# A change to a kernel

A Trainium2 kernel in raw Bass for eight cores. Each change is traced through the code before it is run; then its result is given, and at the end why.

## The inputs

From the reference program:

~~~python
kernel_name = 'mk_vit_tower_d1_tok_img2048_r4_9c4b92'
~~~

The reference program's inputs, by name, type and shape, before any split over the cores:

~~~text
x: float32 [16, 192, 64, 2]
L0_tok_log_dt: float32 [192]
L0_tok_B_ri: float32 [192, 64, 2]
L0_tok_inv_A_real: float32 [192, 64]
L0_tok_A_imag: float32 [192, 64]
L0_attn_qk_w: float32 [512, 512]
L0_attn_vg_w: float32 [1024, 512]
L0_attn_o_w: float32 [512, 512]
L0_attn_a_w: float32 [16, 512]
L0_attn_b_w: float32 [16, 512]
L0_attn_b_bias: float32 [16]
L0_attn_beta_bias: float32 [16]
L0_attn_A_log: float32 [16]
L0_attn_dt_bias: float32 [16]
L0_attn_q_conv_w: float32 [256, 1, 4]
L0_attn_k_conv_w: float32 [256, 1, 4]
L0_attn_v_conv_w: float32 [512, 1, 4]
L0_ffn_gate_up_packed: int32 [2816, 64]
L0_ffn_gate_up_scales: float16 [4, 2816]
L0_ffn_down_packed: int32 [512, 176]
L0_ffn_down_scales: float16 [11, 512]
~~~

## The kernel

This version passes the check below. Parts that the changes do not touch are left out, as marked.

~~~python
import math
from contextlib import ExitStack
import concourse.bass as bass
from concourse import mybir
F32 = mybir.dt.float32
F16 = mybir.dt.float16
F8 = mybir.dt.float8e4
I32 = mybir.dt.int32
ALU = mybir.AluOpType
ACT = mybir.ActivationFunctionType
X = mybir.AxisListType.X
CORES = 8
P = 128
B = 2
T = 192
C = 512
N = 64
H, DK, DV = 16, 16, 32
TC = P // B
NCH = T // TC
SUB = 16
NS = TC // SUB
HH, H8 = 2, 8
U = B * HH
KC = C // P
TAPS = 4
HIST = TAPS - 1
NM = 8
FF = 1408
KF = FF // P
DOWN_FIRST = 6
FG = 2 * FF
NA, NB = 16, 32
HT = T // 2
TP = 16
PC = TC // (2 * TP)
R_POWERS = ((1, 2), (2, 4), (3, 8), (4, 16))
L_POWERS = ((5, 1), (6, 2), (7, 4), (8, 8))
DVE_LEFTS = (1,)
SAMPLES = U * NS
PAIR, COLS = 2 * SUB, 3 * 2 * SUB
# ... lines 42 to 54 left out
UP_PIECES = 4
# ... lines 56 to 65 left out
CODE_LOADS = [10] * UP_PIECES + [9] + [2] * (KF - DOWN_TILES)
# ... lines 67 to 75 left out
def program(nc, ins, out):
    ctx = ExitStack()
    def sb(name, shape, dt=F32):
        return ctx.enter_context(nc.sbuf_tensor(name, shape, dt))
    def sem(name):
        return ctx.enter_context(nc.semaphore(name))
    def dram(name, shape):
        return nc.dram_tensor(name, shape, F32, kind="Internal").ap()
    with ctx:
        names = {"ident": P, "pairs": 2, "by_head": SPAN, "by_row": 4 * SPAN, "lower": 2 * SUB * SUB, "taps": NM * TAPS, "pair_bias": 3}
        consts = sb("consts", [P, sum(names.values())])
        ident, pairs, by_head, by_row, lower, taps, pair_bias = (
            consts[:, a - w:a] for a, w in ((sum(list(names.values())[:n + 1]), w) for n, w in enumerate(names.values())))
# ... lines 89 to 91 left out
        shift = sb("shift", [P, 2], I32)
        decay_rate = sb("decay_rate", [P, 1])
        wqkv, wg, wo = sb("wqkv", [P, KC, 2 * C]), sb("wg", [P, KC, C]), sb("wo", [P, KC, C])
        wab = sb("wab", [P, KC, 2 * H])
        wgu, wdn = sb("wgu", [P, KC, FG]), sb("wdn", [P, KF, C])
        work = sb("work", [P, KF * P + 4 * P + KC * P])
        hid = work[:, 0:KF * P].rearrange("p (m r) -> p m r", r=P)
        sg = work[:, KF * P:(KF + 4) * P].rearrange("p (k n) -> p k n", k=2)
# ... lines 100 to 107 stand in the diff
        stat = sb("stat", [P, NCH, 2, 16])
        cb, cv = sb("cb", [P, NM, B, HIST + TC]), sb("cv", [P, NM, P])
        ee, yy = sb("ee", [P, C]), sb("yy", [P, C])
        gate = sb("gate", [P, KC, P])
        arena = sb("arena", [P, SAMPLES * COLS + SAMPLES * 2 * PAIR])
        tpk = arena[:, 0:SAMPLES * COLS].rearrange("p (n x) -> p n x", x=COLS)
        kksb = arena[:, SAMPLES * COLS:].rearrange("p (n x) -> p n x", x=2 * PAIR)
        kq = sb("kq", [P, 2, SAMPLES, 2, PAIR])
        kt = sb("kt", [P, SAMPLES, PAIR])
        vt, vsb = sb("vt", [P, SAMPLES, DV]), sb("vsb", [P, 2, SAMPLES, DV])
        zz = sb("zz", [P, 2, SAMPLES, 2 * PAIR])
        kkp, zp = sb("kkp", [P, SUB, PAIR]), sb("zp", [P, 4, SUB])
        inv, inv_t = sb("inv", [P, 2, SUB]), sb("inv_t", [P, 2, SUB])
        mask_q = sb("mask_q", [P, SUB, SUB])
        gw = sb("gw", [P, 12, SUB])
        gp = sb("gp", [P, 2, 2 * SUB])
        dec = sb("dec", [P, SUB, SUB])
        am, tm = sb("am", [P, 17 * SUB]), sb("tm", [P, 17 * SUB])
        xm, prod = sb("xm", [P, 64]), ee
        zsb = am[0:2 * H, 0:P]
        pz = sb("pz", [P, SUB, PZ])
        pzh = sb("pzh", [P, 2, SAMPLES, PZ])
        state, carry, rr = sb("state", [P, U, DV]), sb("carry", [P, 3, U, DV]), sb("rr", [P, U, DV])
        osb, norms = sb("osb", [P, SAMPLES, DV]), sb("norms", [P, 3, SAMPLES])
# ... lines 132 to 135 left out
        xri = arena[:, 2120:2120 + 4 * HT].rearrange("p (r t b) -> p r t b", r=2, b=B)
        flat = wdn[:].rearrange("p k n -> p (k n)")
        def cut(q):
            k = q % 2
            if q < UP_PIECES:
                width, nib = UPW, flat[:, 3 * UPW + k * UPW:3 * UPW + (k + 1) * UPW]
# ... lines 142 to 148 stand in the diff
        ps = ctx.enter_context(nc.psum_tensor("ps", [P, 8, 512], F32))
        hd = dram("h_scratch", (NCH, TC, NA, B, NB))
        kkd = dram("kk_scratch", (NCH, SAMPLES, H8 // 2, SUB, 2, PAIR))
        pzd = dram("pz_scratch", (NCH, P, SUB, PZ))
        block = ctx.enter_context(nc.Block())
        def sems(prefix, names):
            return [sem(prefix + n) for n in names.split()]
# ... lines 156 to 162 stand in the diff
        l_sq, l_sum, l_in = sems("l_", "sq sum in")
        k_bd, k_gram, k_sb, k_out, k_in, k_t = sems("k_", "bd gram sb out in t")
        v_sb = sem("v_sb")
        p_z, p_e, p_one, p_ln, p_dif, p_dec, p_mask, p_pz, p_out, p_in = sems("p_", "z e one ln dif dec mask pz out in")
        r_sol, r_key, r_z, r_zp, r_ks, r_r, r_zk, r_s, r_o = sems("r_", "sol key z zp ks r zk s o")
        o_sq, o_on, o_g, o_att, o_res = sems("o_", "sq on g att res")
        f_xn, f_xTp, f_xT, f_gu, f_sg, f_hid, f_y, f_sy, f_res, f_out = sems("f_", "xn xTp xT gu sg hid y sy res out")
        dve_done, pool_done = sem("dve_done"), sem("pool_done")
        N_CONST = 2
        def sp_order(made, fetch, load, evacuate, pairwise, invert, samplewise, down):
# ... lines 173 to 176 left out
            made(0)
            fetch(0)
            evacuate(0)
# ... lines 180 to 183 left out
            made(1)
            invert(0)
            samplewise(0)
            fetch(1)
            load(4)
            evacuate(1)
            pairwise(1)
            made(2)
            fetch(2)
            invert(1)
            samplewise(1)
            evacuate(2)
# ... lines 196 to 198 left out
            down(0)
            down(1)
            down(2)
        def dve_order(rights, lefts, codes, normalise, take, decays, growth, spans, masks, flip, invert, start, resid, renew, output, gated, attend, hidden, down):
# ... lines 203 to 207 left out
            normalise(0)
            codes(1)
            rights(2)
            take(0, 0)
            decays(0)
            rights(3)
            growth(0)
            flip(0)
            spans(0)
            masks(0)
            take(0, 1)
            rights(4)
            invert(0)
            codes(6)
            codes(2)
            resid(0, 0)
            start(0)
            normalise(1)
            rights(5)
            renew(0, 0)
            resid(0, 1)
            renew(0, 1)
            resid(0, 2)
            renew(0, 2)
            resid(0, 3)
            renew(0, 3)
            codes(7)
            output(0)
            gated(0)
            decays(1)
            take(1, 0)
            growth(1)
            attend(0)
            codes(3)
            spans(1)
# ... lines 243 to 249 left out
            take(1, 1)
            hidden(0, 4)
            start(1)
            normalise(2)
            resid(1, 0)
# ... lines 255 to 257 left out
            resid(1, 1)
            take(2, 0)
            renew(1, 1)
            resid(1, 2)
            renew(1, 2)
            resid(1, 3)
# ... lines 264 to 281 left out
            resid(2, 1)
            renew(2, 1)
            hidden(1, 3)
            resid(2, 2)
            renew(2, 2)
            resid(2, 3)
            renew(2, 3)
            output(2)
# ... lines 290 to 292 left out
            attend(2)
            hidden(2, 0)
            hidden(2, 1)
            down(1)
# ... lines 297 to 300 left out
            down(2)
        def pool_order(lefts, codes):
# ... lines 303 to 307 left out
            lefts(3)
            codes(6)
            lefts(4)
            lefts(5)
            codes(2)
# ... lines 313 to 321 stand in the diff
            fetch(0)
            normalise(0)
# ... lines 324 to 330 stand in the diff
            take(0, 1)
            decays(0)
            growth(0)
            half(2)
            sums(0)
# ... lines 336 to 345 stand in the diff
            start(0, 0)
            start(0, 1)
            half(4)
# ... lines 349 to 355 stand in the diff
            take(1, 1)
            act_qk(1)
            growth(1)
            expand(1)
            opened(1)
            attend(0)
            evacuate(1, 0)
            half(5)
            rotate(0)
            evacuate(1, 1)
            sums(1)
            spans(1)
# ... lines 368 to 372 left out
            act_v(1)
            solve(1)
            hidden(0, 5)
            start(1, 0)
            normalise(2)
            start(1, 1)
            turn(2)
            gates(2)
            take(2, 0)
            spread(2)
            act_qk(2)
            take(2, 1)
            expand(2)
            sums(2)
            decays(2)
            growth(2)
            output(1)
            evacuate(2, 0)
            spans(2)
            evacuate(2, 1)
            down(0)
            attend(1)
            rotate(1)
            hidden(1, 0)
            opened(2)
            hidden(1, 1)
            act_v(2)
            solve(2)
# ... lines 401 to 404 left out
            output(2)
            hidden(1, 4)
            hidden(1, 5)
            attend(2)
            rotate(2)
            down(1)
# ... lines 411 to 416 left out
            down(2)
        def pe_order(tok, normalise, project, ab, spread, opened, sums, gram, start, keys, parts, attend, rotate, hidden, down_first, down, warm):
            tok(0)
            tok(1)
            normalise(0)
            project(0, 0)
            ab(0)
            spread(0)
            project(0, 1)
            tok(2)
            keys(0, 0)
            sums(0)
            opened(0)
            gram(0)
            tok(3)
            start(0, 0)
            start(0, 1)
            tok(4)
            normalise(1)
            parts(0, 0)
            keys(0, 1)
            parts(0, 1)
            ab(1)
            keys(0, 2)
            parts(0, 2)
            keys(0, 3)
            parts(0, 3)
            project(1, 0)
            spread(1)
            project(1, 1)
            tok(5)
            attend(0)
            sums(1)
            opened(1)
            gram(1)
            rotate(0)
            hidden(0, 0)
            hidden(0, 1)
            keys(1, 0)
# ... lines 456 to 461 left out
            normalise(2)
# ... lines 463 to 465 left out
            keys(1, 1)
            spread(2)
            project(2, 1)
            parts(1, 1)
            sums(2)
            keys(1, 2)
# ... lines 472 to 488 left out
            keys(2, 1)
            parts(2, 1)
            keys(2, 2)
            parts(2, 2)
            hidden(1, 4)
            keys(2, 3)
# ... lines 495 to 497 left out
            attend(2)
            down(1)
            rotate(2)
# ... lines 501 to 507 left out
            down(2)
        def counted(order, names):
            before, passed = {}, dict.fromkeys(names, 0)
            def noting(name):
                def piece(*at_):
                    before[(name, *at_)] = dict(passed)
                    passed[name] += 1
                return piece
# ... lines 516 to 522 stand in the diff
            scale = cut(q)[1]
            if q < UP_PIECES:
                sides = lambda a: a.rearrange("p (a n) -> p a n", a=2)
                return [(sides(wgu[:, k, :])[:, :, q * UP_HALF:(q + 1) * UP_HALF], sides(value[:, k:4 * UPW:4]), sides(scale)) for k in range(KC)]
            if q == UP_PIECES:
                odd = cut(q)[0].bitcast(F8)
                return [(wdn[:, k, :], (odd if k % 2 else value)[:, k // 2:4 * C:4], scale) for k in range(DOWN_TILES)]
            return [(wdn[:, DOWN_TILES + q - UP_PIECES - 1, :], value[:, 3:4 * C:4], scale)]
        def decoded_before(engine, q):
            passed = DECODE[:DECODE.index(q) + 1]
            engine.wait_ge(dve_decoded, sum(DVE_TILES[p] for p in passed))
            engine.wait_ge(pool_decoded, sum(POOL_TILES[p] for p in passed))
        def sample(g, b, s):
            return (g * B + b) * NS + s
        def by_sample(a):
            return a.rearrange("p (g n h i) -> p g h n i", g=HH, h=2, i=SUB)
        def token_rows(g):
            return hsb[32 * g:32 * g + NA * B, :].rearrange("p (q l) -> p q l", l=NB)
        def token_major(c, b):
            return htok[b * TC:(b + 1) * TC, c, :].rearrange("t (a l) -> t a l", l=NB)
        units = [(g, b) for g in range(HH) for b in range(B)]
        quads = [slice(PAIR * k, PAIR * (k + 1)) for k in range(P // PAIR)]
        def conv_rows(m):
            if m < 4:
                return cv[:, m, :].rearrange("p (b t) -> p b t", b=B), lambda a: a
            there = by_sample(cv[:, 4:8, :].rearrange("p m r -> p (m r)"))[:, (m - 4) // 2, (m - 4) % 2]
            return there.rearrange("p (b s) i -> p b s i", b=B), lambda a: a.rearrange("p b (s i) -> p b s i", i=SUB)
# ... lines 550 to 554 left out
        def _(sp):
# ... lines 556 to 559 left out
            for dst, name in ((wqkv, "wqkv"), (wg, "wg"), (wo, "wo")):
                sp.dma_start(dst[:], ins[name].rearrange("(k p) n -> p k n", p=P)).then_inc(weights_in, 16)
            sp.dma_start(wab[:], ins["wab"].rearrange("(k p) n -> p k n", p=P)).then_inc(weights_in, 16)
            def load_codes(q):
# ... lines 564 to 567 left out
                if q < UP_PIECES:
                    cols = slice(q * UPW, (q + 1) * UPW)
                    for half in range(2):
                        sp.dma_start(words_[half * N:(half + 1) * N], ins["gup"][:, cols]).then_inc(code_in[q], 16)
# ... lines 572 to 574 left out
                elif q == UP_PIECES:
                    sp.wait_ge(a_h, NCH * PC)
                    sp.dma_start(words_[:, 0:C], ins["dnp"][0:P, :]).then_inc(code_in[q], 16)
                    for g in range(8):
                        sp.dma_start(scale[g * 16:g * 16 + 16, 0:C], ins["dns"][g:g + 1, :].to_broadcast([16, C])).then_inc(code_in[q], 16)
                else:
                    y = q - UP_PIECES - 1
                    rest = ins["dnp"][P + 16 * y:P + 16 * y + 16, :]
                    sp.dma_start(words_[:, 0:C], rest.unsqueeze(1).to_broadcast([16, 8, C])).then_inc(code_in[q], 16)
                    sp.dma_start(scale[:, 0:C], ins["dns"][8 + y:9 + y, :].to_broadcast([P, C])).then_inc(code_in[q], 16)
            def made(c):
                sp.wait_ge(a_hsb, 2 * c + 2)
                for g in range(4 if c else 2):
                    sp.dma_start(hd[c, g::4].rearrange("q a b l -> (a b) q l"), token_rows(g)).then_inc(a_hout, 16)
            def fetch(c):
                sp.wait_ge(a_hout, 16 * 4 * (c + 1))
                for b in range(B if c else 1):
                    sp.dma_start(token_major(c, b), hd[c, :, :, b, :]).then_inc(a_hin, 16)
            def evacuate(c):
                sp.wait_ge(k_sb, HH * (c + 1))
                for k, rows_ in enumerate(quads):
                    dst = kkd[c, :, k].rearrange("n j h x -> j n (h x)")
                    sp.dma_start(dst, kksb[rows_.start:rows_.start + SUB]).then_inc(k_out, 16)
# ... lines 598 to 605 left out
            def samplewise(c):
# ... lines 607 to 609 left out
                src = pzd[c].rearrange("(n h) i x -> (h i) n x", h=H8)
                sp.dma_start(pzh[:, c % 2], src).then_inc(p_in, 16)
            def down(c):
                sp.wait_ge(f_res, c + 1)
                for b in range(B):
                    sp.dma_start(out[b, c * TC:(c + 1) * TC, :], htok[b * TC:(b + 1) * TC, c, :]).then_inc(f_out, 16)
            sp_order(made, fetch, load_codes, evacuate, pairwise, invert, samplewise, down)
            sp.wait_ge(a_hout, 16 * 4 * NCH)
# ... lines 618 to 621 left out
        def _(dve):
            count = [0]
            def go(i):
                count[0] += 1
                i.then_inc(dve_done, 1)
            def settle():
                dve.wait_ge(dve_done, count[0])
# ... lines 629 to 638 stand in the diff
            k, r, bits = expw[0], expw[1], expw[2].bitcast(I32)
            def behind(n):
                dve.wait_ge(dve_done, count[0] - n)
                return dve
            halves_ = slice(0, HT), slice(HT, 2 * HT + 1)
# ... lines 644 to 711 left out
            def squares(k):
                lo, im = power_at(k), imaginary_at(k)
                both = powers[:, lo:im + 1:im - lo, :]
                dve.wait_ge(a_pow, k) if k else None
                go(behind(1).tensor_tensor(sq2, both, both, ALU.mult))
                dve.scalar_tensor_tensor(powers[:, imaginary_at(k + 1), :], powers[:, lo, :], 2.0, powers[:, im, :], ALU.mult, ALU.mult).then_inc(a_pow, 1)
# ... lines 718 to 748 left out
            fr4, fi4 = (a.unsqueeze(1).unsqueeze(3).to_broadcast([P, 2, HT, B]) for a in (fr, fi))
            x1, x2 = (arena[:, k * 4 * HT:(k + 1) * 4 * HT].rearrange("p (r t b) -> p r t b", r=2, b=B) for k in (0, 2))
# ... lines 751 to 755 left out
            dve.wait_ge(a_pow, 8)
            settle()
            dve.tensor_tensor(first[:, 0], x1[:, 0], x2[:, 0], ALU.subtract).then_inc(a_first, 1)
            dve.scalar_tensor_tensor(first[:, 1], x1[:, 1], -1.0, x2[:, 1], ALU.mult, ALU.subtract).then_inc(a_first, 1)
            dve.wait_ge(const_in, 16 * N_CONST)
            settle()
            dve.wait_ge(a_first, 2)
            dve.tensor_tensor(pair_bias[:, 1:2], pair_bias[:, 1:2], pair_bias[:, 2:3], ALU.add).then_inc(dve_set, 1)
# ... lines 764 to 770 stand in the diff
                    at_ = power_at(k)
                    full = [P, 2, TP, m]
                    old, new = right[:, :, :, 0:m], right[:, :, :, m:2 * m]
                    cross = ee[:, 0:2 * TP * m].rearrange("p (r t j) -> p r t j", r=2, j=m)
                    go(dve.tensor_tensor(new, old, powers[:, at_, cols].unsqueeze(1).unsqueeze(3).to_broadcast(full), ALU.mult))
                    step(dve.tensor_tensor(cross, right[:, ::-1, :, 0:m], powers[:, at_ + 1:at_ + 3, cols].unsqueeze(3).to_broadcast(full), ALU.mult))
                    last = dve.tensor_tensor(new, new, cross, ALU.add)
# ... lines 778 to 785 stand in the diff
                    full = [P, 2, TP, w]
                    old, new = left[:, :, :, 0:w], left[:, :, :, w:2 * w]
                    cross = ee[:, 0:2 * TP * w].rearrange("p (r t j) -> p r t j", r=2, j=w)
# ... lines 789 to 795 stand in the diff
                if q in UNPACK_AFTER:
                    decoded_before(dve, UNPACK_AFTER[q])
                def unpacking(part, spare):
# ... lines 799 to 805 stand in the diff
                    unpacking(src, spare).then_inc(unpacked, 1)
                else:
                    by = shift[:, 0:1] if q < UP_PIECES else shift[:, 1:2]
                    step(dve.tensor_scalar(nib, src, by, HIGH_NIBBLES, ALU.logical_shift_left, ALU.bitwise_and))
                    unpacking(nib, src).then_inc(unpacked, 1)
                dve.wait_ge(unpacked, DECODE.index(q) + 1)
                for tile, value, scale in coded(q)[POOL_TILES[q]:]:
                    dve.tensor_tensor(tile, value, scale, ALU.mult).then_inc(dve_decoded, 1)
            def rsqrt(y, v, t, by_row=False):
                step(dve.tensor_scalar(y.bitcast(I32), v.bitcast(I32), -0.5, RSQRT_BITS, ALU.mult, ALU.add))
# ... lines 816 to 824 left out
            def norm(c, w, src):
                st = stat[:, c, w]
                step(dve.bn_stats(st[:, 0:6], src))
# ... lines 828 to 835 left out
            def normalise(c):
                dve.wait_ge(a_hin, 16 * B * (c + 1))
                norm(c, 0, htok[:, c, :])
            def take(c, half):
                dve.wait_ge(b_tap, NM * c + 4 * half + 4)
                ms = range(4 * half, 4 * half + 4)
                for q in range(1, TAPS):
                    for m in ms:
                        there, like = conv_rows(m)
                        i = dve.scalar_tensor_tensor(there, like(cb[:, m, :, q:q + TC]), taps[:, m, q:q + 1], there, ALU.mult, ALU.add)
                        i.then_inc(b_conv, 1) if half == 0 and (q, m) == (TAPS - 1, ms[-1]) else go(i)
# ... lines 847 to 850 left out
                dve.wait_ge(b_vadd if half else b_conv, c + 1)
                dve.tensor_copy(cb[:, ms[0]:ms[-1] + 1, :, 0:HIST], cb[:, ms[0]:ms[-1] + 1, :, TC:TC + HIST]).then_inc(b_vhist if half else b_hist, 1)
            full = [P, SUB, SUB]
            def decays(c):
# ... lines 855 to 859 left out
            def growth(c):
# ... lines 861 to 866 left out
            def spans(c):
# ... lines 868 to 895 left out
            def invert(c):
# ... lines 897 to 903 left out
                turn = xm[:, 0:8].rearrange("p (g i) -> p g i", i=2)
# ... lines 905 to 933 left out
            def resid(c, s):
                n = NS * c + s
                here, by_unit, grown_k, _, decay = unit_parts(c, s)
                dve.wait_ge(p_in, 16 * (c + 1))
                dve.wait_ge(r_ks, n + 1)
                step(dve.tensor_tensor(carry[:, 0], by_unit(ps[:, 7, 0:P]), grown_k, ALU.mult))
                dve.wait_ge(v_sb, c + 1)
                dve.tensor_tensor(rr[:], carry[:, 0], vsb[:, c % 2, here, :], ALU.subtract).then_inc(r_r, 1)
                dve.wait_ge(r_s, n)
                step(dve.tensor_tensor(carry[:, 1], state[:], decay, ALU.mult))
            def renew(c, s):
# ... lines 945 to 947 left out
                dve.tensor_tensor(state[:], carry[:, 1], by_unit(ps[:, 3, 0:P]), ALU.subtract).then_inc(r_s, 1)
                step(dve.tensor_tensor(carry[:, 2], by_unit(ps[:, 3, P:2 * P]), grown_q, ALU.mult))
                dve.wait_ge(o_on, c)
                dve.tensor_tensor(osb[:, here, :], carry[:, 2], by_unit(ps[:, 3, 2 * P:3 * P]), ALU.subtract).then_inc(r_o, 1)
            def output(c):
                total, root, spare = norms[:, 0], norms[:, 1], norms[:, 2]
# ... lines 954 to 956 left out
                rsqrt(root, total, spare)
                step(dve.tensor_tensor(osb[:], osb[:], root.unsqueeze(2).to_broadcast([P, SAMPLES, DV]), ALU.mult))
                dve.transpose(yy[:], osb[:].rearrange("p n v -> p (n v)")).then_inc(o_on, 1)
            def gated(c):
# ... lines 961 to 965 left out
                for g in range(HH):
                    there, opened = (a[:, 2 * g:2 * g + 2, :].rearrange("p h (n i) -> p h n i", i=SUB) for a in (of, gate))
                    i = dve.tensor_tensor(there, by_sample(yy[:])[:, g], opened, ALU.mult)
                i.then_inc(o_g, 1)
            def attend(c):
                dve.wait_ge(o_att, c + 1)
                dve.tensor_tensor(htok[:, c, :], htok[:, c, :], ps[:, OUT_BANK[c], :], ALU.add).then_inc(o_res, 1)
                dve.wait_ge(o_res, c + 1)
                norm(c, 1, htok[:, c, :])
            def hidden(c, j):
# ... lines 976 to 979 left out
                dve.tensor_tensor(hid[:, m:m + w, :].rearrange("p m r -> p (m r)"), sg[:, n % 2, 0:w * P], ps[:, 4 + n % 2, 2 * P:(2 + w) * P], ALU.mult).then_inc(f_hid, 1)
            def down(c):
                st = stat[:, c, 1]
                dve.wait_ge(f_sy, c + 1)
                step(dve.tensor_scalar(st[:, 12:13], st[:, 12:13], 1.0 / C, EPS_Y / FP8_SCALE ** 4, ALU.mult, ALU.add))
                rsqrt(st[:, 13:14], st[:, 12:13], st[:, 14:15], True)
                dve.scalar_tensor_tensor(htok[:, c, :], ps[:, 6, :], st[:, 13:14], htok[:, c, :], ALU.mult, ALU.add).then_inc(f_res, 1)
# ... lines 987 to 993 stand in the diff
                i.then_inc(pool_done, 1)
            def settle():
                pool.wait_ge(pool_done, count[0])
            def step(i):
                go(i)
                settle()
            def lefts(i):
                cols = slice(i * TP, (i + 1) * TP)
# ... lines 1002 to 1008 stand in the diff
                    full = [P, 2, TP, w]
                    old, new = left[:, :, :, 0:w], left[:, :, :, w:2 * w]
                    real = powers[:, at_, cols].unsqueeze(1).unsqueeze(3).to_broadcast(full)
                    sides = powers[:, at_ + 1:at_ + 3, cols].unsqueeze(3).to_broadcast(full)
                    go(pool.tensor_tensor(new, old, real, ALU.mult))
                    if m < NA // 2:
                        cross = left_t[:].rearrange("p t a -> p (t a)")[:, 0:2 * TP * w].rearrange("p (r t j) -> p r t j", r=2, j=w)
                        step(pool.tensor_tensor(cross, left[:, ::-1, :, 0:w], sides, ALU.mult))
# ... lines 1017 to 1021 left out
                    pool.tensor_tensor(new[:, 1], new[:, 1], left_t[:], ALU.add).then_inc(a_left, 1)
            def codes(q):
                pool.wait_ge(unpacked, DECODE.index(q) + 1)
                if q == UP_PIECES:
# ... lines 1026 to 1030 left out
        def _(act):
            act.dma_start(cc[:, 0:3, :], ins["coef"]).then_inc(set_in, 16)
            act.wait_ge(sin_in, 1)
            act.activation(cc[:, 6:8, :], cc[:, 6:8, :], ACT.Sin).then_inc(sin_out, 1)
            act.wait_ge(a_pow, 4)
            act.activation(powers[:, 3:13:3, :], powers[:, 4:14:3, :], ACT.Copy, scale=-1.0).then_inc(a_neg, 1)
# ... lines 1037 to 1055 stand in the diff
                    act.dma_start(hd[c, g::4].rearrange("q a b l -> (a b) q l"), token_rows(g)).then_inc(a_hout, 16)
            def fetch(c):
                act.wait_ge(a_hout, 16 * 4 * (c + 1))
                act.dma_start(token_major(c, 1), hd[c, :, :, 1, :]).then_inc(a_hin, 16)
            def rows_used(*piece):
                n = before_act[piece]
                act.wait_ge(b_xTp, n["normalise"])
                act.wait_ge(l_sum, n["act_qk"])
                act.wait_ge(f_xTp, n["attend"])
                act.wait_ge(f_sy, n["down"])
            def normalise(c):
                st = stat[:, c, 0]
                act.wait_ge(n_scale, before_dve["normalise", c]["normalise"] + before_dve["normalise", c]["attend"] + 1)
                rows_used("normalise", c)
                act.activation(xn[:], htok[:, c, :], ACT.Identity, scale=st[:, 9:10], bias=st[:, 11:12]).then_inc(b_xn, 1)
            def turn(c):
# ... lines 1072 to 1075 left out
                act.activation(xT[:].rearrange("p k r -> p (k r)"), ps[:, 4, :], ACT.Copy).then_inc(b_xT, 1)
            def taken(c, half):
                ms = slice(4 * half, 4 * half + 4)
                act.wait_ge(b_qkv, 2 * c + half + 1)
                act.activation(cb[:, ms, :, HIST:], ps[:, 5 - half, :].rearrange("p (m b t) -> p m b t", m=4, b=B), ACT.Copy).then_inc(b_cb, 1)
                act.wait_ge(b_cb, 2 * c + half + 1)
                for m in range(4 * half, 4 * half + 4):
                    there, like = conv_rows(m)
                    act.activation(there, like(cb[:, m, :, 0:TC]), ACT.Copy, scale=taps[:, m, 0:1]).then_inc(b_tap, 1)
            def take(c, half):
                if half == 0:
# ... lines 1087 to 1094 left out
            def act_qk(c):
# ... lines 1096 to 1100 left out
            def expand(c):
# ... lines 1102 to 1104 left out
                for which in (1, 0):
                    src = cv[:, 2 * which:2 * which + 2, :].rearrange("p g (n i) -> p g n i", i=SUB)
                    for h in range(2):
                        dst = kq[:, c % 2, :, which, h * SUB:(h + 1) * SUB].rearrange("p (g n) i -> p g n i", g=HH)
                        act.activation(dst, src, ACT.Copy, scale=pairs[:, h:h + 1]).then_inc(k_bd, 1)
            def solve(c):
                act.wait_ge(p_in, 16 * (c + 1))
                act.wait_ge(r_z, HH * c)
                for h in range(2):
                    dst = tpk[:, :, 0:2 * PAIR].rearrange("p n (z x) -> p n z x", z=2)[:, :, :, h * SUB:(h + 1) * SUB]
                    src = pzh[:, c % 2, :, 0:2 * SUB].rearrange("p n (z x) -> p n z x", z=2)
                    act.activation(dst, src, ACT.Copy, scale=pairs[:, h:h + 1]).then_inc(r_sol, 1)
            def sums(c):
                act.wait_ge(l_sum, c + 1)
                act.wait_ge(p_mask, c)
                act.activation(zp[:, 2:4, :], ps[:, 5, 0:2 * SUB].rearrange("p (z i) -> p z i", z=2)[:, ::-1], ACT.Copy).then_inc(l_in, 1)
            def gates(c):
                act.wait_ge(b_ab, c + 1)
                act.wait_ge(p_pz, c)
                act.activation(zsb, ps[0:2 * H, 6, 0:P], ACT.Copy).then_inc(b_zsb, 1)
            def spread(c):
                act.wait_ge(b_zp, c + 1)
                act.wait_ge(p_z, c)
                act.activation(zp[:, 0:2, :], ps[:, 6, P:P + 2 * SUB].rearrange("p (z i) -> p z i", z=2), ACT.Copy).then_inc(b_zin, 1)
            def act_v(c):
                act.wait_ge(b_vadd, c + 1)
                if c >= 2:
                    act.wait_ge(r_r, NS * (c - 1))
                act.activation(vsb[:, c % 2], vt[:], ACT.Silu).then_inc(v_sb, 1)
            def opened(c):
                act.wait_ge(b_gp, c + 1)
                act.wait_ge(o_g, c)
                act.activation(gate[:].rearrange("p m r -> p (m r)"), ps[:, 6, :], ACT.Silu).then_inc(b_gate, 1)
            def decays(c):
                act.wait_ge(p_z, c + 1)
                act.activation(gw[:, 4:6, :], gw[:, 2:4, :], ACT.Exp).then_inc(p_e, 1)
            def growth(c):
                act.wait_ge(p_one, c + 1)
                act.activation(gw[:, 7, :], gw[:, 4, :], ACT.Ln).then_inc(p_ln, 1)
            def spans(c):
# ... lines 1145 to 1147 left out
                act.activation(gw[:, 9, :], gp[:, 0, SUB:], ACT.Exp).then_inc(p_dec, 1)
            def evacuate(c, g):
                act.wait_ge(k_out, 64 * c)
                act.wait_ge(k_gram, HH * c + g + 1)
                dst = kksb[:, g * B * NS:(g + 1) * B * NS, :].rearrange("p n (h q i) -> p n q h i", h=2, q=2)
                src = ps[:, 1 + g, :].rearrange("p (n q h i) -> p n q h i", q=2, h=2, i=SUB)
                for q in range(2):
                    i = act.activation(dst[:, :, q], src[:, :, q], ACT.Copy)
                i.then_inc(k_sb, 1)
            def start(c, g):
# ... lines 1158 to 1160 left out
                act.activation(zz[:, c % 2, g * B * NS:(g + 1) * B * NS, :].rearrange("p n x -> p (n x)"), ps[:, 1 + g, :], ACT.Copy).then_inc(r_zp, 1)
            def output(c):
# ... lines 1163 to 1165 left out
            def attend(c):
                st = stat[:, c, 1]
                act.wait_ge(n_scale, before_dve["attend", c]["normalise"] + before_dve["attend", c]["attend"] + 1)
                rows_used("attend", c)
                src = htok[:, c, :].rearrange("p (w k s) -> p k s w", k=KC, s=2)
                act.activation(xn[:].rearrange("p (k s w) -> p k s w", k=KC, s=2), src, ACT.Identity, scale=st[:, 9:10], bias=st[:, 11:12]).then_inc(f_xn, 1)
            def rotate(c):
                act.wait_ge(f_xTp, c + 1)
                act.wait_ge(f_gu, len(PAIRS) * c)
                act.activation(x2T[:].rearrange("p k r -> p (k r)"), ps[:, OUT_BANK[c], :], ACT.Copy).then_inc(f_xT, 1)
            def hidden(c, j):
# ... lines 1177 to 1179 left out
                if n >= 2:
                    act.wait_ge(f_hid, n - 1)
                act.activation(sg[:, n % 2, 0:w * P], ps[:, 4 + n % 2, 0:w * P], ACT.Silu, scale=FP8_SCALE).then_inc(f_sg, 1)
            def down(c):
                st = stat[:, c, 1]
# ... lines 1185 to 1191 stand in the diff
            pe.wait_ge(dve_set, 1)
            def emptied_4(*piece):
                n = before_pe[piece]
                pe.wait_ge(b_xT, n["normalise"])
                pe.wait_ge(b_cb, n["project"] // 2 * 2)
                if n["hidden"]:
                    pe.wait_ge(f_hid, (n["hidden"] + 1) // 2 * 2 - 1)
            def emptied_5(*piece):
                n = before_pe[piece]
                pe.wait_ge(l_in, n["sums"])
# ... lines 1202 to 1204 left out
            def emptied_6(*piece):
                n = before_pe[piece]
                pe.wait_ge(b_zsb, n["ab"])
                pe.wait_ge(b_zin, n["spread"])
                pe.wait_ge(b_gate, n["opened"])
                pe.wait_ge(o_res, min(n["attend"], IN_BANK_6))
                pe.wait_ge(f_xT, min(n["rotate"], IN_BANK_6))
                pe.wait_ge(f_res, n["down"])
            def emptied_for_attend(*piece):
# ... lines 1214 to 1216 left out
                else:
                    n = before_pe[piece]
                    pe.wait_ge(a_hsb, 2 * NCH)
                    pe.wait_ge(o_res, n["attend"])
                    pe.wait_ge(f_xT, n["rotate"])
            def transposed(dst, src, done):
                for k in range(KC):
                    i = pe.transpose(dst[:, k * P:(k + 1) * P], src[:, k * P:(k + 1) * P], ident)
                i.then_inc(done, 1)
            def product(dst, left, right, n=KC):
                for k in range(n):
# ... lines 1228 to 1242 stand in the diff
                emptied_4("normalise", c)
                transposed(ps[:, 4, :], xn[:], b_xTp)
            def project(c, half):
                pe.wait_ge(b_xT, c + 1)
                (emptied_4 if half else emptied_5)("project", c, half)
                if half == 0 and c == 0:
                    pe.wait_ge(weights_in, 16 * 4)
                for m in range(4 * half, 4 * half + 4):
                    i = product(ps[:, 5 - half, (m % 4) * P:(m % 4 + 1) * P], lambda k: wqkv[:, k, m * P:(m + 1) * P], lambda k: xT[:, k, :])
                i.then_inc(b_qkv, 1)
            def ab(c):
# ... lines 1254 to 1256 left out
                product(ps[0:2 * H, 6, 0:P], lambda k: wab[:, k, :], lambda k: xT[:, k, :]).then_inc(b_ab, 1)
            def spread(c):
                pe.wait_ge(b_zsb, c + 1)
                emptied_6("spread", c)
                for z in range(2):
                    for s in range(NS):
                        for u, (g, b) in enumerate(units):
                            i = pe.matmul(ps[32 * u:32 * u + 32, 6, P + z * SUB:P + (z + 1) * SUB], by_row[0:2 * H, 2 * z + g, EARLY - H8 * s:SPAN - H8 * s],
                                          zsb[:, b * TC + s * SUB:b * TC + (s + 1) * SUB], start=(s == 0), stop=(s == NS - 1))
                i.then_inc(b_zp, 1)
            def opened(c):
                emptied_6("opened", c)
                pe.wait_ge(weights_in, 16 * 4)
                pe.wait_ge(b_xT, c + 1)
                for m in range(KC):
                    i = product(ps[:, 6, m * P:(m + 1) * P], lambda k: wg[:, k, m * P:(m + 1) * P], lambda k: xT[:, k, :])
                i.then_inc(b_gp, 1)
            def sums(c):
                pe.wait_ge(l_sq, c + 1)
                emptied_5("sums", c)
                for s in range(NS):
                    for u, (g, b) in enumerate(units):
                        at_ = g * P + b * TC + s * SUB
                        src = sq[:].rearrange("p (z x) -> p z x", z=2)[:, :, at_:at_ + SUB]
                        i = pe.matmul(ps[32 * u:32 * u + 32, 5, 0:2 * SUB], by_head[:, EARLY - H8 * s:SPAN - H8 * s], src, start=(s == 0), stop=(s == NS - 1))
                i.then_inc(l_sum, 1)
            def gram(c):
# ... lines 1284 to 1286 left out
                for g in range(HH):
                    for b in range(B):
                        for s in range(NS):
                            for rows_ in quads:
                                n, at_ = sample(g, b, s), (b * NS + s) * 2 * PAIR
                                i = pe.matmul(ps[rows_.start:rows_.start + SUB, 1 + g, at_:at_ + 2 * PAIR], cv[rows_, 2 + g, b * TC + s * SUB:b * TC + (s + 1) * SUB],
                                              kq[rows_, c % 2, n].rearrange("p q x -> p (q x)"), start=True, stop=True)
                    i.then_inc(k_gram, 1)
            def start(c, g):
# ... lines 1296 to 1298 left out
                for at_ in range(B * NS):
                    n = g * B * NS + at_
                    for rows_ in quads:
                        i = pe.matmul(ps[rows_, 1 + g, at_ * 2 * PAIR:(at_ + 1) * 2 * PAIR], tpk[rows_, n, 0:PAIR], tpk[rows_, n, PAIR:], start=True, stop=True)
                i.then_inc(r_z, 1)
            def tiles(s):
                return [(u, u * NS + s, rows_) for u in range(U) for rows_ in quads]
            def keys(c, s):
                n = NS * c + s
                pe.wait_ge(k_bd, 4 * (c + 1))
                pe.wait_ge(r_s, n)
                for u, at_, rows_ in tiles(s):
                    i = pe.matmul(ps[rows_, 7, u * DV:(u + 1) * DV], kq[rows_, c % 2, at_, 1], state[rows_, u], start=True, stop=True)
                i.then_inc(r_ks, 1)
                pe.wait_ge(r_o, n)
                for u, at_, rows_ in tiles(s):
                    pe.matmul(ps[rows_, 3, P + u * DV:P + (u + 1) * DV], kq[rows_, c % 2, at_, 0], state[rows_, u], start=True, stop=True)
            def parts(c, s):
                n = NS * c + s
                pe.wait_ge(r_r, n + 1)
                pe.wait_ge(r_zp, HH * (c + 1))
                for first in (PAIR, 0):
                    for u, at_, rows_ in tiles(s):
                        to = (0 if first else 2 * P) + u * DV
                        i = pe.matmul(ps[rows_, 3, to:to + DV], zz[rows_, c % 2, at_, first:first + PAIR], rr[rows_, u], start=True, stop=True)
                i.then_inc(r_zk, 1)
            def warm(i):
                pe.wait_ge(r_r, before_pe["warm", i]["keys"])
                for _ in range(WARM):
                    pe.matmul(ps[:, 7, P:2 * P], ident, ident, start=True, stop=True)
            def attend(c):
                pe.wait_ge(o_g, c + 1)
                emptied_for_attend("attend", c)
                product(ps[:, OUT_BANK[c], :], lambda k: of[:, k, :], lambda k: wo[:, k, :]).then_inc(o_att, 1)
            def rotate(c):
                pe.wait_ge(f_xn, c + 1)
                emptied_for_attend("rotate", c)
                transposed(ps[:, OUT_BANK[c], :], xn[:], f_xTp)
            def hidden(c, j):
# ... lines 1338 to 1344 left out
                for a, first in enumerate((0, FF)):
# ... lines 1346 to 1356 left out
            def down(c):
# ... lines 1358 to 1409 left out
~~~

## The check

Each version is built for the chip and then run in the instruction-level simulator with its race detector on. The run must end, and the outputs must be finite and agree with the reference within bounds. A version can fail by a data race, a semaphore race, a deadlock, NaN or inf, wrong values, a read of memory that it has not written, or a refusal by the build. The simulator fills memory that was never written with NaN and refuses most reads of bytes that still belong to an earlier tile. The race detector takes semaphore waits and drains, with what follows from them, as order. Queue order serves between TensorE's matmuls and transposes, except in the row-tile case below; on another engine it does not order a compute instruction's write after an earlier compute instruction's read, whatever the distance. It also counts as data races, when nothing orders them, two engines on one PSUM bank and 32-partition quadrant, reads included; two matmuls from different row tiles of one tiling mode into one bank and quadrant; and two Pool instructions in which different Q7 cores both read or both write the same 16 partitions, the cores being counted from each operand's start partition. A wait on an engine's compute instruction covers its earlier compute instructions. Most reads of SBUF or PSUM bytes last written under another tensor's name are refused, padding included.

## Change 1, to the kernel above

~~~diff
--- before.py
+++ after.py
@@ -100,8 +100,7 @@
         x2T = work[:, (KF + 4) * P:].rearrange("p (k r) -> p k r", r=P)
         powers = sb("powers", [P, 26, HT])
         first = sb("first", [P, 2, HT, B])
-        right, left = sb("right", [P, 2, TP, NB]), sb("left", [P, 2, TP, NA * B])
-        padded = sb("padded", [P, 2, TP, 2, NB])
+        rights_, lefts_ = sb("right", [P, 2, 2, TP, NB]), sb("left", [P, 2, 2, TP, NA * B])
         left_t = sb("left_t", [P, TP, NA])
         htok, xn, xT = sb("htok", [P, NCH, C]), sb("xn", [P, C]), sb("xT", [P, KC, P])
         hsb, sq = sb("hsb", [P, C]), xn
@@ -142,7 +141,7 @@
                 code_, scale_ = flat[:, k * UPW:(k + 1) * UPW], flat[:, 2 * UPW + k * UPW // 2:2 * UPW + (k + 1) * UPW // 2]
             else:
                 width = C
-                own = padded[:].rearrange("p r t h l -> p (r t h l)") if q == UP_PIECES else work
+                own = rights_[:].rearrange("p k r t l -> p (k r t l)") if q == UP_PIECES else work
                 code_, scale_ = own[:, k * C:(k + 1) * C], own[:, 2 * C + k * C // 2:2 * C + (k + 1) * C // 2]
                 nib = own[:, 3 * C:4 * C]
             return code_.bitcast(I32), scale_.bitcast(F16), nib.bitcast(I32), width
@@ -156,7 +155,7 @@
         const_in, weights_in, exp_in, set_in, x_in, dve_set, sin_in, sin_out = sems("", "const_in weights_in exp_in set_in x_in dve_set sin_in sin_out")
         code_in = [sem("code_in%d" % q) for q in range(len(TILES))]
         unpacked, dve_decoded, pool_decoded = (sem(n) for n in ("unpacked", "dve_decoded", "pool_decoded"))
-        a_pow, a_neg, a_first, a_zero, a_right, a_left, a_pad, a_h, a_hsb, a_hout, a_hin = sems("a_", "pow neg first zero right left pad h hsb hout hin")
+        a_pow, a_neg, a_first, a_right, a_left, a_turn, a_h, a_hsb, a_hout, a_hin = sems("a_", "pow neg first right left turn h hsb hout hin")
         n_scale = sem("n_scale")
         b_xn, b_xTp, b_xT, b_qkv, b_cb, b_tap, b_conv, b_silu, b_hist, b_vadd, b_vhist = sems("b_", "xn xTp xT qkv cb tap conv silu hist vadd vhist")
         b_ab, b_zsb, b_zp, b_zin, b_gp, b_gate = sems("b_", "ab zsb zp zin gp gate")
@@ -313,9 +312,7 @@
             codes(7)
             codes(3)
             codes(4)
-        def act_order(pad, half, made, fetch, normalise, turn, take, act_qk, expand, solve, sums, gates, spread, act_v, opened, decays, growth, spans, evacuate, start, output, attend, rotate, hidden, down):
-            pad(0)
-            pad(1)
+        def act_order(half, made, fetch, normalise, turn, take, act_qk, expand, solve, sums, gates, spread, act_v, opened, decays, growth, spans, evacuate, start, output, attend, rotate, hidden, down):
             half(0)
             half(1)
             made(0)
@@ -324,7 +321,6 @@
             turn(0)
             take(0, 0)
             gates(0)
-            pad(2)
             spread(0)
             act_qk(0)
             expand(0)
@@ -336,10 +332,8 @@
             evacuate(0, 0)
             spans(0)
             evacuate(0, 1)
-            pad(3)
             act_v(0)
             half(3)
-            pad(4)
             opened(0)
             solve(0)
             normalise(1)
@@ -349,7 +343,6 @@
             turn(1)
             gates(1)
             output(0)
-            pad(5)
             spread(1)
             take(1, 0)
             decays(1)
@@ -516,7 +509,7 @@
             order(*(noting(name) for name in names))
             return before
         before_dve = counted(dve_order, ("rights", "lefts", "codes", "normalise", "take", "decays", "growth", "spans", "masks", "flip", "invert", "start", "resid", "renew", "output", "gated", "attend", "hidden", "down"))
-        before_act = counted(act_order, ("pad", "half", "made", "fetch", "normalise", "turn", "take", "act_qk", "expand", "solve", "sums", "gates", "spread", "act_v", "opened", "decays", "growth", "spans", "evacuate", "start", "output", "attend", "rotate", "hidden", "down"))
+        before_act = counted(act_order, ("half", "made", "fetch", "normalise", "turn", "take", "act_qk", "expand", "solve", "sums", "gates", "spread", "act_v", "opened", "decays", "growth", "spans", "evacuate", "start", "output", "attend", "rotate", "hidden", "down"))
         before_pe = counted(pe_order, ("tok", "normalise", "project", "ab", "spread", "opened", "sums", "gram", "start", "keys", "parts", "attend", "rotate", "hidden", "down_first", "down", "warm"))
         def coded(q):
             value = cut(q)[2].bitcast(F8)
@@ -629,10 +622,10 @@
             def step(i):
                 go(i)
                 settle()
-            for a in (cb[:, :, :, 0:HIST], state[:], gp[:], tm[:], ps[:, 1:3, :], right[:, 1, :, 0]):
+            for a in (cb[:, :, :, 0:HIST], state[:], gp[:], tm[:], ps[:, 1:3, :], rights_[:, :, 1, :, 0]):
                 go(dve.memset(a, 0.0))
             settle()
-            go(dve.memset(right[:, 0, :, 0], 1.0))
+            go(dve.memset(rights_[:, :, 0, :, 0], 1.0))
             step(dve.memset(tm[:, 0:256:17], 1.0))
             dve.wait_ge(exp_in, 16)
             ai, br, bi, ar, t1, t2, s_, c_, em, er, ei, t3, fr, fi = (cc[:, i, :] for i in range(14))
@@ -764,7 +757,9 @@
             dve.wait_ge(dve_set, 1)
             def rights(i):
                 cols = slice(i * TP, (i + 1) * TP)
-                dve.wait_ge(a_pad, 2 * i)
+                right = rights_[:, i % 2]
+                if i >= 2:
+                    dve.wait_ge(a_h, i - 1)
                 dve.wait_ge(a_neg, 1)
                 step(dve.tensor_copy(right[:, :, :, 1], powers[:, 0:2, cols]))
                 for k, m in R_POWERS:
@@ -778,8 +773,10 @@
                     last.then_inc(a_right, 1) if k == 4 else step(last)
             def lefts(i):
                 cols = slice(i * TP, (i + 1) * TP)
+                left = lefts_[:, i % 2]
                 dve.wait_ge(a_neg, 2)
-                dve.wait_ge(a_h, i)
+                if i >= 2:
+                    dve.wait_ge(a_h, i - 1)
                 step(dve.tensor_copy(left[:, :, :, 0:B], first[:, :, cols, :]))
                 for k, m in L_POWERS:
                     at_, w = power_at(k), m * B
@@ -789,7 +786,7 @@
                     go(dve.tensor_tensor(new, old, powers[:, at_, cols].unsqueeze(1).unsqueeze(3).to_broadcast(full), ALU.mult))
                     step(dve.tensor_tensor(cross, left[:, ::-1, :, 0:w], powers[:, at_ + 1:at_ + 3, cols].unsqueeze(3).to_broadcast(full), ALU.mult))
                     last = dve.tensor_tensor(new, new, cross, ALU.add)
-                    last.then_inc(a_left, 1) if k == 8 else step(last)
+                    last.then_inc(a_turn, 1) if k == 8 else step(last)
             def codes(q):
                 src, _, nib, _ = cut(q)
                 dve.wait_ge(code_in[q], 16 * CODE_LOADS[q])
@@ -799,7 +796,7 @@
                     step(dve.tensor_scalar(spare, part, MAGNITUDES, 2, ALU.bitwise_and, ALU.logical_shift_right))
                     return dve.scalar_tensor_tensor(part, part, SIGNS, spare, ALU.bitwise_and, ALU.bitwise_or)
                 if q == UP_PIECES:
-                    spare = padded[:].rearrange("p r t h l -> p (r t h l)")[:, C:2 * C].bitcast(I32)
+                    spare = rights_[:].rearrange("p k r t l -> p (k r t l)")[:, C:2 * C].bitcast(I32)
                     step(dve.tensor_scalar(nib, src, 4, HIGH_NIBBLES, ALU.logical_shift_left, ALU.bitwise_and))
                     step(dve.tensor_scalar(src, src, HIGH_NIBBLES, None, ALU.bitwise_and))
                     step(unpacking(nib, spare))
@@ -987,7 +984,6 @@
             dve_order(rights, lefts, codes, normalise, take, decays, growth, spans, masks, flip, invert, start, resid, renew, output, gated, attend, hidden, down)
         @block.gpsimd
         def _(pool):
-            pool.memset(padded[:], 0.0).then_inc(a_zero, 1)
             count = [0]
             def go(i):
                 count[0] += 1
@@ -1002,7 +998,9 @@
                 pool.wait_ge(a_first, 2)
                 pool.wait_ge(a_neg, 2)
                 pool.wait_ge(a_pow, 8)
-                pool.wait_ge(a_h, i)
+                left = lefts_[:, i % 2]
+                if i >= 2:
+                    pool.wait_ge(a_h, i - 1)
                 step(pool.tensor_copy(left[:, :, :, 0:B], first[:, :, cols, :]))
                 for k, m in L_POWERS:
                     at_, w = power_at(k), m * B
@@ -1037,19 +1035,11 @@
             act.wait_ge(a_pow, 8)
             act.activation(powers[:, 16:26:3, :], powers[:, 15:25:3, :], ACT.Copy, scale=-1.0).then_inc(a_neg, 1)
             act.wait_ge(const_in, 16 * N_CONST)
-            act.wait_ge(a_zero, 1)
-            def pad(i):
-                act.wait_ge(a_right, i + 1)
-                act.wait_ge(a_h, i)
-                for h in range(2):
-                    part = slice(h * N, (h + 1) * N)
-                    act.activation(padded[part, :, :, h, :], right[part], ACT.Copy).then_inc(a_pad, 1)
             def half(i):
                 act.wait_ge(a_h, i + 1)
                 act.wait_ge(a_hout, 16 * 4 * (i // PC))
-                part = slice(i % PC * 128, (i % PC + 1) * 128)
-                src, dst = (a.rearrange("p (h x) -> p h x", h=2)[:, :, part] for a in (ps[:, 0, :], hsb[:]))
-                act.activation(dst, src, ACT.Copy).then_inc(a_hsb, 1)
+                part = slice(i % PC * P, (i % PC + 1) * P)
+                act.activation(hsb[:].rearrange("p (h x) -> p h x", h=2)[:, :, part], ps[:, 0:8:7, 2 * P:][:, :, part], ACT.Copy).then_inc(a_hsb, 1)
             def made(c):
                 act.wait_ge(a_hsb, 2 * c + 2)
                 for g in range(2, 4):
@@ -1185,7 +1175,7 @@
                 act.wait_ge(f_y, c + 1)
                 rows_used("down", c)
                 act.activation(xn[:], ps[:, 6, :], ACT.Square, accum_out=st[:, 12:13]).then_inc(f_sy, 1)
-            act_order(pad, half, made, fetch, normalise, turn, take, act_qk, expand, solve, sums, gates, spread, act_v, opened, decays, growth, spans, evacuate, start, output, attend, rotate, hidden, down)
+            act_order(half, made, fetch, normalise, turn, take, act_qk, expand, solve, sums, gates, spread, act_v, opened, decays, growth, spans, evacuate, start, output, attend, rotate, hidden, down)
         @block.tensor
         def _(pe):
             pe.wait_ge(const_in, 16 * N_CONST)
@@ -1228,15 +1218,20 @@
                     i = pe.matmul(dst, left(k), right(k), start=(k == 0), stop=(k == n - 1))
                 return i
             def tok(i):
-                pe.wait_ge(a_zero, 1)
-                pe.wait_ge(a_hsb, i)
-                pe.wait_ge(a_pad, 2 * i + 2)
-                pe.wait_ge(a_left, i + 1)
+                pe.wait_ge(a_right, i + 1)
+                if i >= 2:
+                    pe.wait_ge(a_hsb, i - 1)
+                if i in DVE_LEFTS:
+                    pe.wait_ge(a_turn, 1 + DVE_LEFTS.index(i))
+                else:
+                    pe.wait_ge(a_left, i + 1 - sum(k < i for k in DVE_LEFTS))
                 for t in range(TP):
                     g, q = t % 4, i % PC * (TP // 4) + t // 4
-                    dst = ps[32 * g:32 * g + 32, 0, :].rearrange("p (h x) -> p h x", h=2)[:, :, q * NB:(q + 1) * NB]
-                    pe.matmul(dst, left[:, 0, t, :], padded[:, 0, t, :, :], start=True, stop=False)
-                    x = pe.matmul(dst, left[:, 1, t, :], padded[:, 1, t, :, :], start=False, stop=True)
+                    for r in range(2):
+                        for h in range(2):
+                            part = slice(h * N, (h + 1) * N)
+                            dst = ps[32 * g:32 * g + 32, 7 * h, 2 * P + q * NB:2 * P + (q + 1) * NB]
+                            x = pe.matmul(dst, lefts_[part, i % 2, r, t, :], rights_[part, i % 2, r, t, :], start=(r == 0), stop=(r == 1))
                 x.then_inc(a_h, 1)
             def normalise(c):
                 pe.wait_ge(b_xn, c + 1)
~~~

### Trace

1. The diff, in order.
 - `right`, `left` and `padded` become `rights_` and `lefts_`, each `[P, 2, 2, TP, 32]`, with a slot axis.
 - `cut` takes the q=4 code buffer from `rights_`.
 - Semaphores `a_zero` and `a_pad` go, and `a_turn` comes.
 - `pad` leaves `act_order` and `before_act`.
 - The memsets of column 0 go to `rights_`.
 - `rights`, DVE `lefts` and Pool `lefts` pick slot `i % 2` and wait `a_h >= i - 1` from i=2. DVE `lefts` increments `a_turn`.
 - `codes` takes its spare area from `rights_`.
 - The Pool memset of `padded` goes.
 - `half` reads PSUM banks 0 and 7, columns 256 and up.
 - `tok` writes banks 0 and 7 with 64-row matmuls, and its waits change.

2. Space. The old tensors held 2·16·32 + 2·16·32 + 2·16·2·32 = 1024 + 1024 + 2048 = 4096 words per partition. The new ones hold 2048 + 2048 = 4096. The footprint does not move.

3. The q=4 codes. `own` spans 2·2·16·32 = 2048 = 4C words, as `padded` did. The SP load waits `a_h >= NCH * PC` = 6, so all six `tok` calls have read `rights_` by then. Reads and writes stay under the one tensor name. The spare area C:2C is written by `tensor_scalar` before `unpacking` reads it. This closes.

4. Initialisation. `rights_[:, :, 1, :, 0]` is a `[P, 2, 16]` view set to 0 and `rights_[:, :, 0, :, 0]` is set to 1, for both slots. `rights(i)` copies column 1 and doubles with m = 2, 4, 8, 16, filling 2..31. Column 0 is never overwritten before the codes. `lefts` fills 0:2 and doubles through w = 2, 4, 8, 16, filling all 32 columns. Every matmul operand byte is written.

5. Slot reuse. Could `rights(2)` overwrite slot 0 under `tok(0)`? It waits `a_h >= 1`, which is the end of `tok(0)`. `rights(3)` waits for 2 and `rights(5)` for 4. Pool `lefts(3)` takes slot 1 after `a_h >= 2`, and `tok(1)` had itself waited for DVE `lefts(1)`, so that cross-engine overwrite is ordered too.

6. Counts of left sides. `DVE_LEFTS = (1,)`. `tok(0)` waits `a_left >= 1`. `tok(1)` waits `a_turn >= 1`. `tok(2)` waits `a_left >= 3 - 1 = 2`, which is Pool's second piece. `tok(5)` waits for 5, and Pool makes 0, 2, 3, 4, 5. Separate semaphores leave no mixed increments, and no wait points forward in a cycle in the printed lines.

7. The new matmul. Both operands lie on partitions 0..63 or 64..127, and the output is 32 partitions by 32 columns. `h=0` goes to bank 0 and `h=1` to bank 7. The Trainium skill's PSUM page says that two row tiles writing one bank and quadrant collide; here each row tile has its own bank. In each bank the order is r=0 with start, then r=1, so one group is open at a time. For i=0 q runs 0..3, giving columns 256..383. For i=1 q runs 4..7, giving 384..511. i=2 returns to 256. `half` takes `ps[:, 0:8:7, 2 * P:]`, shape `[P, 2, 256]`, part 128 wide, matching `hsb` seen as `[P, 2, 256]`. Values and shapes agree.

8. Bank 7 against DVE `resid`. Can `tok(3)` write bank 7 while `resid(0, 0)` reads `ps[:, 7, 0:P]`? `resid` waits `p_in >= 16`. That DMA comes from SP `samplewise(0)`, which is placed after `made(1)`, and `made(1)` waits `a_hsb >= 4`, which is `half(3)` after `tok(3)`. Ordered. For `tok(4)`, PE `start(0, *)` comes first, but its waits (lines 1296-1298) are left out, so whether they cover DVE's read cannot be shown. `tok(5)` follows `parts(0, 3)`, which waits `r_r >= 4`, after the last bank-7 read of chunk 0.

9. Bank 0 and bank 7 between PE and ACT. The removed line was `pe.wait_ge(a_hsb, i)`: before `tok(i)` every `half` up to i-1 had finished reading. The new lines are `if i >= 2: pe.wait_ge(a_hsb, i - 1)`. With i=1 there is no wait on `a_hsb` at all. `half(0)` on ACT waits `a_h >= 1`, reached at the end of `tok(0)`, and then reads banks 0 and 7, columns 256..383, on all 128 partitions. `tok(1)`, next on PE, writes banks 0 and 7, columns 384..511, on quadrants 0..3. The bytes are disjoint, but banks and quadrants are the same.

10. Does another wait of `tok(1)` imply `half(0)`? It waits `a_right >= 2` and `a_turn >= 1`. Printed `rights(1)` waits `a_neg >= 1`, with no `a_h` because i < 2. Printed `lefts(1)` waits `a_neg >= 2`, again with no `a_h`. Both `a_neg` increments precede the ACT queue's `half(0)`. In the other direction, `half(0)` needs only `a_h >= 1` and a zero count of `a_hout`. Neither is ordered after the other. The skill's PSUM page counts a TensorE write against a ScalarE read in one bank and quadrant as a collision even at disjoint columns.

11. The same gap later. `tok(2)` waits `a_hsb >= 1`, so it knows of `half(0)` only, while `half(1)` reads banks 0 and 7, columns 384..511. `tok(2)` writes the same banks in columns 256..383. The byte overlap between `tok(2)` and `half(0)` is closed by that wait, but the bank overlap with `half(1)` is not. Likewise `keys(0, 0)` writes `ps[rows_, 7, 0:...]` after `tok(2)`, waiting only `k_bd` and `r_s`. `k_bd` comes from ACT `expand(0)`. The printed ACT order puts `half(2)` after `expand(0)`, so `k_bd` does not cover `half(2)`'s read of bank 7. A second pair is unordered.

12. Weighing. Space, initialisation, slot reuse, counts, shapes and tiling hold. The waits spare the bytes by double buffering column ranges of a bank, while the checked resource is the whole bank per quadrant. The first pair met is `half(0)` against `tok(1)`, at the very start and on every schedule unordered. It comes before any output could differ. The forecast is a PSUM bank conflict reported as a data race.

Verdict before the run: it fails with a data race (chance of passing: 4 in 100).

### Result

The version failed with a data race.

~~~text
PsumBankConflict: PSUM bank conflict (core 0): PE WRITE(ps) and the earlier Activation READ(ps) both use PSUM bank 0, partitions 0-31, and nothing orders them: the earlier instruction is Activation instruction #5 and engine PE is only synchronized with Activation instructions through #4.
Prior Instruction I-1844 : ACT Activation wait:S[a_hout]>=0 out=[dt.float32@hsb_set:[[512, 128], [256, 2], [1, 128]]] in=[dt.float32@ps_set+256:[[4096, 128], [3584, 2], [1, 128]], 0, 1, 0] func=ActivationFunctionType.Copy  update:S[a_hsb]++1
Current Instruction I-2293 :  PE Matmult wait:S[a_turn]>=1 out=[dt.float32@ps_set+384:[[4096, 32], [1, 32]]] in=[dt.float32@right_set+1024:[[2048, 64], [1, 32]], dt.float32@left_set+1024:[[2048, 64], [1, 32]]] start_tensor_calc=True stop_tensor_calc=False tile_size=(64, 32) tile_position=(0, 0) 
~~~

## Trying a fix

Steps 9 to 11 found this fault. Activation instruction #5 is `half(0)` and the PE write at `ps_set+384` is `tok(1)` in bank 0, with `a_hsb` unawaited. A kindred gap needs a wait, `keys(0, 0)` against `half(2)`, and `tok(4)` against `resid(0, 0)` in bank 7 may need one.

~~~diff
--- before.py
+++ after.py
@@ -1220,6 +1220,7 @@
             def tok(i):
                 pe.wait_ge(a_right, i + 1)
-                if i >= 2:
-                    pe.wait_ge(a_hsb, i - 1)
+                pe.wait_ge(a_hsb, i)
+                if i >= 2 * PC:
+                    pe.wait_ge(r_r, before_pe["tok", i]["keys"])
                 if i in DVE_LEFTS:
                     pe.wait_ge(a_turn, 1 + DVE_LEFTS.index(i))
@@ -1301,4 +1302,5 @@
             def keys(c, s):
                 n = NS * c + s
+                pe.wait_ge(a_hsb, before_pe["keys", c, s]["tok"])
                 pe.wait_ge(k_bd, 4 * (c + 1))
                 pe.wait_ge(r_s, n)
~~~

Each `tok` and `keys` now follows every earlier `half`, and `tok(4)` follows the read in `resid(0, 0)`. `tok(3)` must not wait for `r_r`, since `resid(0, 0)` needs `made(1)` and so `half(3)`; the bound `2 * PC` = 4 spares it. In the printed orders no awaited `half` stands behind the waiting piece. The new risk is a cycle, or another use of bank 7, in left-out lines; passing is the likelier end. Chance of passing: 77 in 100.

The patched version passed the check.

The check confirms that the patch closes the reported fault without a deadlock; the patched version was not run on a chip. The first wait cures it, giving up the overlap of `tok(1)` with `half(0)`; the slots of `rights_` and `lefts_` stay. "Steps 9 to 11 found this fault" is too wide: steps 9 and 10 found it, and step 11 is about other pairs. The `r_r` need rests on the left-out waits of `start`. No run tested the bank 7 waits alone.

## Why change 1 failed

The stated check counts one PSUM bank and 32-partition quadrant, reads included, so disjoint columns are no defence. Before the change `pe.wait_ge(a_hsb, i)` put each `tok` behind every earlier `half`, and `tok` did not use bank 7. The change leaves `tok(1)` with no wait on `a_hsb`, so its writes to banks 0 and 7 are unordered with the reads of `half(0)`.

A chip would be harmed if the two overlap: the PSUM page of the Trainium skill measured TensorE writes against ScalarE reads at disjoint columns as `PSUM_COLLISION`, status 1004, with wrong data.

The trace in hindsight. The forecast was right, and by the true cause, which steps 9 and 10 found.

Step 11 is false in "the bank overlap with `half(1)` is not". PE's `normalise(0)`, ahead of `tok(2)`, waits `b_xn >= 1`; ACT issues that after `half(1)`, and a wait on an engine's compute instruction covers its earlier compute instructions.

Its other pair, `keys(0, 0)` against `half(2)` on bank 7, holds in the printed lines, but the run stopped before showing it. The patched version closes it with the `a_hsb` wait in `keys`.

Step 8 left `tok(4)` against `resid(0, 0)` open on left-out lines. The result does not settle it; the patched version orders the pair with the `r_r` wait in `tok`, from i=4 on.

To carry over. When a change double-buffers column ranges inside one PSUM bank and relaxes the wait on the reader, check each write against the reader of the other range too, since order is needed per bank and quadrant. Count as closed any pair that an earlier wait on a later instruction of the reading engine already covers.
